# Projection phase reworked: Q/K three-part split shared between the scalar and vector engines, per-chunk load semaphores, PSUM clearing moved, and the vector engine's attention step reordered

A Trainium2 kernel in raw Bass, reviewed for correctness before it was run.

## The reference

~~~python
import numpy as np
import jax
import jax.numpy as jnp
def _softmax(x, axis=-1):
    return jax.nn.softmax(x, axis=axis)
def _gelu(x):
    return jax.nn.gelu(x, approximate=True)
def _silu(x):
    return jax.nn.silu(x)
def _sigmoid(x):
    return jax.nn.sigmoid(x)
def _layernorm(x, axis=-1, eps=1e-05):
    m = jnp.mean(x, axis=axis, keepdims=True)
    v = jnp.var(x, axis=axis, keepdims=True)
    return (x - m) / jnp.sqrt(v + eps)
def _scatter_add(tgt, idx, src, axis=0):
    return tgt.at[idx].add(src)
def _segment_sum(src, seg, n):
    return jax.ops.segment_sum(src, seg, n)
kernel_name = 'mk_flamingo_gated_d1_seqx_r8_4a3878'
def setup_inputs(seed: int=0):
    np.random.seed(seed)
    _w = jnp.asarray
    def _rec_inputs():
        import jax
        import jax.numpy as jnp
        _rk = jax.random.key(seed)
        x = -0.0002928 + 1 * jax.random.normal(jax.random.fold_in(_rk, 1), (16, 128, 128), jnp.float32)
        _lenS = 128 - jax.random.randint(jax.random.fold_in(_rk, 7), (16,), 0, max(1, 128 // 4) + 1, jnp.int32)
        _lenS2 = 128 - jax.random.randint(jax.random.fold_in(_rk, 8), (16,), 0, max(1, 128 // 4) + 1, jnp.int32)
        _ctx_1024P = jax.random.normal(jax.random.fold_in(_rk, 11), (16, 16, 128), jnp.float32)
        _ctx_1024c = jax.random.dirichlet(jax.random.fold_in(_rk, 511), 0.3 * jnp.ones((16,), jnp.float32), (16, 128))
        _ctx_1024t = jnp.einsum('bsk,bkd->bsd', _ctx_1024c, _ctx_1024P)
        _ctx_1024t = _ctx_1024t * jax.lax.rsqrt(jnp.mean(jnp.square(_ctx_1024t)) + 1e-12) * 0.953939
        ctx_1024 = -1.39393e-06 + 0.999914 * (_ctx_1024t + 0.3 * jax.random.normal(jax.random.fold_in(_rk, 611), (16, 128, 128), jnp.float32))
        _g = jax.random.normal(jax.random.fold_in(_rk, 9001), (2, 1), jnp.float32)
        _g = jnp.sign(_g) * jnp.maximum(jnp.abs(_g), 1.0) + (_g == 0) * 1.0
        g_xattn = _g[0]
        g_ffn = _g[1]
        return (x, ctx_1024, g_xattn, g_ffn)
    x, ctx_1024, g_xattn, g_ffn = _rec_inputs()
    def _L0_xattn_setup():
        import jax, jax.numpy as jnp
        import numpy as np
        D = 128
        H = 16
        HD = D // H
        SCALE = float(np.sqrt(HD))
        key = jax.random.key(seed)
        ks = jax.random.split(key, 12)
        B, T = (2, 256)
        std = 1.0 / np.sqrt(D)
        return {'query': jax.random.normal(ks[0], (B, T, D), jnp.float32), 'key_': jax.random.normal(ks[1], (B, T, D), jnp.float32), 'value': jax.random.normal(ks[2], (B, T, D), jnp.float32), 'Wq': jax.random.normal(ks[3], (D, D), jnp.float32) * std, 'bq': jax.random.normal(ks[4], (D,), jnp.float32) * std, 'Wk': jax.random.normal(ks[5], (D, D), jnp.float32) * std, 'bk': jax.random.normal(ks[6], (D,), jnp.float32) * std, 'Wv': jax.random.normal(ks[7], (D, D), jnp.float32) * std, 'bv': jax.random.normal(ks[8], (D,), jnp.float32) * std, 'Wo': jax.random.normal(ks[9], (D, D), jnp.float32) * std, 'bo': jax.random.normal(ks[10], (D,), jnp.float32) * std}
    _L0_xattn_all = _L0_xattn_setup()
    _L0_xattn_in = {k: v for k, v in _L0_xattn_all.items() if k in ('Wq', 'bq', 'Wk', 'bk', 'Wv', 'bv', 'Wo', 'bo')}
    del _L0_xattn_all
    def _L0_ffn_setup():
        import jax, jax.numpy as jnp
        import numpy as np
        B, S, D, E, K = (4, 256, 128, 8, 2)
        H = 4 * D
        key = jax.random.key(seed)
        ks = jax.random.split(key, 4)
        sc = lambda n: 1.0 / np.sqrt(n)
        return {'x': jax.random.normal(ks[0], (B, S, D), jnp.float32), 'gate_w': jax.random.normal(ks[1], (D, E), jnp.float32) * sc(D), 'gate_b': jnp.zeros((E,), jnp.float32), 'w1': jax.random.normal(ks[2], (E, D, H), jnp.float32) * sc(D), 'b1': jnp.zeros((E, H), jnp.float32), 'w2': jax.random.normal(ks[3], (E, H, D), jnp.float32) * sc(H), 'b2': jnp.zeros((E, D), jnp.float32)}
    _L0_ffn_all = _L0_ffn_setup()
    _L0_ffn_in = {k: v for k, v in _L0_ffn_all.items() if k in ('gate_w', 'gate_b', 'w1', 'b1', 'w2', 'b2')}
    del _L0_ffn_all
    return {'x': x, 'ctx_1024': ctx_1024, 'g_xattn': g_xattn, 'g_ffn': g_ffn, 'L0_xattn_Wq': _L0_xattn_in['Wq'], 'L0_xattn_bq': _L0_xattn_in['bq'], 'L0_xattn_Wk': _L0_xattn_in['Wk'], 'L0_xattn_bk': _L0_xattn_in['bk'], 'L0_xattn_Wv': _L0_xattn_in['Wv'], 'L0_xattn_bv': _L0_xattn_in['bv'], 'L0_xattn_Wo': _L0_xattn_in['Wo'], 'L0_xattn_bo': _L0_xattn_in['bo'], 'L0_ffn_gate_w': _L0_ffn_in['gate_w'], 'L0_ffn_gate_b': _L0_ffn_in['gate_b'], 'L0_ffn_w1': _L0_ffn_in['w1'], 'L0_ffn_b1': _L0_ffn_in['b1'], 'L0_ffn_w2': _L0_ffn_in['w2'], 'L0_ffn_b2': _L0_ffn_in['b2']}
def reference(x, ctx_1024, g_xattn, g_ffn, L0_xattn_Wq, L0_xattn_bq, L0_xattn_Wk, L0_xattn_bk, L0_xattn_Wv, L0_xattn_bv, L0_xattn_Wo, L0_xattn_bo, L0_ffn_gate_w, L0_ffn_gate_b, L0_ffn_w1, L0_ffn_b1, L0_ffn_w2, L0_ffn_b2):
    import jax
    import jax.numpy as jnp
    def _L0_xattn_ref(query, key_, value, Wq, bq, Wk, bk, Wv, bv, Wo, bo):
        import jax, jax.numpy as jnp
        import numpy as np
        D = 128
        H = 16
        HD = D // H
        SCALE = float(np.sqrt(HD))
        B, Tq, _ = query.shape
        Q = (query @ Wq.T + bq).reshape(B, Tq, H, HD).transpose(0, 2, 1, 3)
        K = (key_ @ Wk.T + bk).reshape(B, -1, H, HD).transpose(0, 2, 1, 3)
        V = (value @ Wv.T + bv).reshape(B, -1, H, HD).transpose(0, 2, 1, 3)
        scores = jnp.einsum('bhqd,bhkd->bhqk', Q, K) / SCALE
        attn = jax.nn.softmax(scores, axis=-1)
        ctx = jnp.einsum('bhqk,bhkd->bhqd', attn, V)
        ctx = ctx.transpose(0, 2, 1, 3).reshape(B, Tq, D)
        return ctx @ Wo.T + bo
    def _L0_ffn_ref(x, gate_w, gate_b, w1, b1, w2, b2):
        import jax, jax.numpy as jnp
        import numpy as np
        B, S, D, E, K = (4, 256, 128, 8, 2)
        H = 4 * D
        Bx, Sx, Dx = x.shape
        n_exp = w1.shape[0]
        logits = jnp.einsum('bsd,de->bse', x, gate_w) + gate_b
        scores = jax.nn.softmax(logits, axis=-1)
        topk_s, topk_i = jax.lax.top_k(scores, K)
        onehot = jax.nn.one_hot(topk_i, n_exp, dtype=scores.dtype)
        dispatch = jnp.einsum('bske,bsk->bse', onehot, topk_s)
        xf = x.reshape(-1, Dx)
        wf = dispatch.reshape(-1, n_exp)
        out = jnp.zeros_like(xf)
        for i in range(n_exp):
            wi = wf[:, i:i + 1]
            h = jax.nn.relu(xf * wi @ w1[i] + b1[i])
            y = h @ w2[i] + b2[i]
            out = jnp.where(wi > 0, y, out)
        return out.reshape(Bx, Sx, Dx)
    x = x + jnp.tanh(g_xattn[0]) * _L0_xattn_ref(_layernorm(x, axis=-1), ctx_1024, ctx_1024, L0_xattn_Wq, L0_xattn_bq, L0_xattn_Wk, L0_xattn_bk, L0_xattn_Wv, L0_xattn_bv, L0_xattn_Wo, L0_xattn_bo)
    x = x + jnp.tanh(g_ffn[0]) * _L0_ffn_ref(_layernorm(x, axis=-1), L0_ffn_gate_w, L0_ffn_gate_b, L0_ffn_w1, L0_ffn_b1, L0_ffn_w2, L0_ffn_b2)
    return x
_drawn_inputs = setup_inputs
def setup_inputs(seed=0):
    import zlib
    import numpy as np
    out = dict(_drawn_inputs(seed))
    spreads = {'L0_ffn_gate_b': (0.0, 0.1), 'L0_ffn_b1': (0.0, 0.1), 'L0_ffn_b2': (0.0, 0.1)}
    factors = {}
    for name, (base, spread) in spreads.items():
        noise = np.random.default_rng([zlib.crc32(name.encode()), seed]).standard_normal(out[name].shape)
        drawn = base * np.exp(spread * noise) if base else spread * noise
        out[name] = jnp.asarray(drawn.astype(out[name].dtype))
    for name, factor in factors.items():
        out[name] = (out[name] * factor).astype(out[name].dtype)
    return out
~~~

## The kernel before

This version passed the check below.

Parts that the change does not touch are left out, as marked.

~~~python
import numpy as np
import concourse.bass as bass
from concourse import mybir
from contextlib import ExitStack
SEQS, QLEN, D = 16, 128, 128
HEADS, HD = 16, 8
EXPERTS, HID = 8, 512
TOKENS = SEQS * QLEN
P = 128
CHUNK = 4
CT = CHUNK * QLEN
CHUNKS = SEQS // CHUNK
PAIRS = HEADS // 2
TERMS = 6
STACK = 2 * TERMS * HD
NPART = 3
VW = HD + 1
HC = HID // P
CAP = TOKENS + P
TILES = TOKENS // P + EXPERTS - 1
RW = 2 * D + 1
WROW = HID + HC * D + HC
EPS = 1e-5
FIRST_PACK = (("wq", D), ("wk", D), ("wv", D), ("ident", P), ("bq", 1), ("bk", 1))
LATE_PACK = (("wo", D), ("gate_w", EXPERTS), ("eights", EXPERTS), ("region", EXPERTS), ("upto", EXPERTS * EXPERTS),
             ("tiles_no", TILES), ("token_no", SEQS), ("b2f", D), ("my_expert", 1), ("spare", RW))
HALF_PACK = (("identb", P), ("before", P))
ROW_PACK = (("bv", D), ("one_row", P), ("bo", D), ("gate_b", EXPERTS), ("gates", 2))
TERM_PARTS = {"q": (0, 1, 2, 0, 1, 0), "k": (0, 0, 0, 1, 1, 2)}
def build(nc, io):
    fp32, bf16 = mybir.dt.float32, mybir.dt.bfloat16
    i32, u32 = mybir.dt.int32, mybir.dt.uint32
    ALU, ACT, AX = mybir.AluOpType, mybir.ActivationFunctionType, mybir.AxisListType
    ds = bass.ds
    parts_dram = {n: nc.dram_tensor(f"{n}_parts_dram", [CHUNKS, TERMS, 2, HD, PAIRS, CT], bf16, kind="Internal").ap()
                  for n in "kq"}
    rows_dram = nc.dram_tensor("rows_dram", [EXPERTS * CAP + P, RW], fp32, kind="Internal").ap()
    with ExitStack() as ctx:
        def sb(name, shape, dt=fp32):
            return ctx.enter_context(nc.sbuf_tensor(name, shape, dt))
        def sem(name):
            return ctx.enter_context(nc.semaphore(name))
# ... lines 43 to 45 left out
        def field(pack, fields, name):
            at = 0
            for n, w in fields:
                if n == name:
                    return packs[pack][:, at:at + w]
                at += w
        wq, wk, wv, ident, bq, bk = (field("first", FIRST_PACK, n) for n, _ in FIRST_PACK)
        (wo, gate_w, eights, region, upto, tiles_no, token_no, b2f, my_expert, spare) = (
            field("late", LATE_PACK, n) for n, _ in LATE_PACK)
        upto = upto.rearrange("p (e f) -> p e f", e=EXPERTS)
        token_no = token_no.bitcast(i32)
        identb, before = (field("half", HALF_PACK, n) for n, _ in HALF_PACK)
        bv, one_row, bo, gate_b, gate_in = (field("row", ROW_PACK, n) for n, _ in ROW_PACK)
        gates = sb("gates", [P, 2])
        onesb = sb("onesb", [P, P], bf16)
        x = sb("x", [P, SEQS, D])
        routed = sb("routed", [P, SEQS, RW])
        x1, xn = routed[:, :, 0:D], routed[:, :, D:2 * D]
        ctxT = sb("ctxT", [P, TOKENS])
        stats = sb("stats", [P, SEQS, 6])
        mv = sb("mv", [P, SEQS, 2])
        veps = sb("veps", [P, SEQS])
        rstd = sb("rstd", [P, SEQS])
        power = sb("power", [P, SEQS])
        xnT = sb("xnT", [P, CT])
        proj = {n: sb(f"{n}_proj", [P, CT]) for n in "kq"}
        rest = {n: sb(f"{n}_rest", [P, CT]) for n in "kq"}
        part = {n: [sb(f"{n}_part{u}", [P, NPART, CT], bf16) for u in range(2)] for n in "kq"}
        qst = sb("qst", [P, CHUNKS, 2, PAIRS, CT], bf16)
        kst = sb("kst", [STACK + 2, CHUNKS, PAIRS, CT], bf16)
        vall = sb("vall", [P, SEQS, HEADS, VW])
        smax = [sb(f"smax{u}", [P, HEADS]) for u in range(2)]
        nmax = [sb(f"nmax{u}", [P, 2, HEADS], bf16) for u in range(2)]
        nmaxT = [sb(f"nmaxT{u}", [2 * HEADS, P], bf16) for u in range(2)]
        probs = [sb(f"probs{u}", [P, HEADS, P]) for u in range(2)]
        oT = [sb(f"oT{u}", [P, CT]) for u in range(2)]
        rsum = sb("rsum", [P, HEADS])
        heads_out = sb("heads_out", [P, HEADS, HD])
# ... lines 84 to 97 left out
        tile_e, tile_r = sb("tile_e", [P, TILES]), sb("tile_r", [P, TILES])
        tab = sb("tab", [1, 2 * TILES + EXPERTS], i32)
        R = 6
        spaces = {"qst": qst[:, :, :, :, :].rearrange("p c h g t -> p (c h g t)").bitcast(fp32), "ctxT": ctxT[:, :]}
        used = {"qst": 0, "ctxT": 0}
        def take(n, place="qst"):
            used[place] += n
# ... lines 105 to 107 left out
        w1cur = [take(HID + HC) for u in range(R)]
        rows = [take(RW) for u in range(R)]
        rowsT = [take(P, "ctxT") for u in range(R)]
        hidT = [take(HC * P).rearrange("p (c t) -> p c t", c=HC) for u in range(R)]
        result = [take(D, "ctxT") for u in range(R)]
        tokens = [sb(f"tokens{u}", [P, 1], i32) for u in range(R)]
        b2r = sb("b2r", [P, D])
        b2p = sb("b2p", [P, D], bf16)
        b2m = sb("b2m", [P, D], bf16)
        pick = sb("pick", [P, TILES], bf16)
        bank = [ctx.enter_context(nc.psum_tensor(f"bank{i}", [P, CT], fp32)) for i in range(8)]
        s_w = sem("weights_loaded")
        s_xin = sem("x_loaded")
        s_cin = sem("ctx_loaded")
        s_gates = sem("gates_ready")
        s_zero = sem("stack_zeroed")
        s_ones = sem("ones_ready")
        s_kones = sem("k_ones_loaded")
        s_spare = sem("spare_stored")
        s_rstd = sem("rstd_ready")
        s_veps = sem("variance_plus_eps_ready")
        s_first = sem("first_weights_loaded")
        s_xb = sem("x_plus_bias_ready")
        s_pool = sem("pool_own_order")
        s_xn = sem("xn_ready")
        s_xt = sem("xn_transposed")
        s_xtc = sem("xnT_ready")
        s_proj = {n: sem(f"{n}_projected") for n in "kq"}
        s_evac = {n: sem(f"{n}_evacuated") for n in "kq"}
        s_part = {n: sem(f"{n}_parts_ready") for n in "kq"}
        s_store = {n: [sem(f"{n}_even_parts_stored"), sem(f"{n}_odd_parts_stored")] for n in "kq"}
        s_v = sem("v_projected")
        s_vc = sem("v_ready")
        s_stack = [sem(f"stack_{c}_loaded") for c in range(CHUNKS)]
        s_chain = sem("dve_own_order")
        s_s1 = sem("score_quarters_ready")
        s_mx = sem("maxima_quarters_taken")
        s_nm = sem("minus_max_ready")
        s_mt = sem("max_transposed")
        s_mtc = sem("max_copied")
# ... lines 148 to 184 left out
        class Order:
            def __init__(self, eng, s):
                self.eng, self.sem, self.n, self.base = eng, s, 0, 0
            def after(self, ins):
                self.n += 1
                ins.then_inc(self.sem, 1)
                self.eng.wait_ge(self.sem, self.base + self.n)
            def loop(self, i, length, since):
                self.base, self.n = since + i * length, 0
        def wait(eng, s, value):
            if not (isinstance(value, int) and value <= 0):
                eng.wait_ge(s, value)
        class Item:
            def __init__(self, n, lag, ring, i=None):
# ... lines 199 to 201 left out
                else:
                    k = n - lag
                    self.no, self.u, self.lap, self.no2 = ring * i + k, k % ring, i + k // ring, k % 2
        def pipeline(eng, items, first, ring, one_step, more=None):
            def straight(n):
                one_step(lambda lag: Item(n, lag, ring) if 0 <= n - lag < items else None)
# ... lines 208 to 217 left out
        LAG_UP, LAG_DOWN = 1, 2
        PV_BANKS = (4, 7)
        QUARTERS = 4
        EXPERTS_FIRST = 11
        assert (TILES - EXPERTS_FIRST) % R == 0 and EXPERTS_FIRST >= LAG_DOWN + R - 1
        def attention(eng, one_step, more=None):
            pipeline(eng, SEQS, LAG_OUT, CHUNK, one_step, more)
        def attention_straight(one_step, more):
            for n in range(SEQS + LAG_OUT):
                one_step(lambda lag: Item(n, lag, CHUNK) if 0 <= n - lag < SEQS else None)
                if n >= SEQS:
                    more(n - SEQS)
        def chunk(c):
            return slice(c * CHUNK, (c + 1) * CHUNK)
        def experts(eng, one_step):
            pipeline(eng, TILES, EXPERTS_FIRST, R, one_step)
        def experts_straight(one_step):
            for n in range(TILES + LAG_DOWN):
                one_step(lambda lag: Item(n, lag, R) if 0 <= n - lag < TILES else None)
        def tok(u):
            return slice(u * QLEN, (u + 1) * QLEN)
        STORES, LOADS = 3, 4
        ALL_W = 16 * 3
        def split(eng, order_after, n, c):
            to = part[n][c % 2]
            eng.wait_ge(s_evac[n], c + 1)
            wait(eng, s_part[n], c)
            order_after(eng.tensor_tensor(rest[n][:, :], proj[n][:, :], to[:, 0, :], ALU.subtract))
            order_after(eng.tensor_copy(to[:, 1, :], rest[n][:, :]))
            eng.tensor_tensor(to[:, 2, :], rest[n][:, :], to[:, 1, :], ALU.subtract).then_inc(s_part[n], 1)
        def pads(eng, parity):
            for e in range(parity, EXPERTS, 2):
                first = eng.value_load(tab[0:1, 2 * TILES + e:2 * TILES + e + 1], min_val=0, max_val=EXPERTS * CAP)
                eng.dma_start(rows_dram[ds(first, P), :], spare).then_inc(s_pad, 16)
        block = ctx.enter_context(nc.Block())
        @block.sync
        def _(sp):
            def load_x(c):
                wait(sp, s_xin, 16 * c)
                sp.dma_start(x[:, CHUNK * c:CHUNK * (c + 1), :], io["x"][:, CHUNK * c:CHUNK * (c + 1), :]).then_inc(s_xin, 16)
            for c in range(CHUNKS):
                load_x(c)
            sp.dma_start(kst[STACK:STACK + 2].rearrange("r c g t -> r (c g t)"), io["ones"]).then_inc(s_kones, 16)
            sp.wait_ge(s_kones, 16)
            def store(c):
                for n in "kq":
                    sp.wait_ge(s_part[n], c + 1)
                    terms = parts_dram[n][c].rearrange("s h d g t -> (h d g) s t")
                    for s0, s1 in ((0, 3), (3, 5), (5, 6)):
                        k = TERM_PARTS[n][s0:s1]
                        src = part[n][c % 2][:, k[0]:k[0] + len(set(k)), :]
                        if len(set(k)) < len(k):
                            src = src.to_broadcast([P, len(k), CT])
                        sp.dma_start(terms[:, s0:s1, :], src).then_inc(s_store[n][c % 2], 16)
            def load(c):
                for n in "kq":
                    sp.wait_ge(s_store[n][c % 2], 16 * STORES * (c // 2 + 1))
                    if n == "q":
                        sp.wait_ge(s_zero, c + 1)
                    for hp in range(2):
                        dst = kst[hp * TERMS * HD:(hp + 1) * TERMS * HD, c] if n == "k" else \
                            qst[hp * TERMS * HD:(hp + 1) * TERMS * HD, c, hp]
                        sp.dma_start(dst.rearrange("r g t -> r (g t)"),
                                     parts_dram[n][c, :, hp].rearrange("s d g t -> s d (g t)")).then_inc(s_stack[c], 16)
            store(0)
            store(1)
            load(0)
            sp.wait_ge(s_mrow[0], 16)
            load(1)
            store(2)
            sp.wait_ge(s_mrow[1], 16)
            load(2)
            store(3)
            sp.wait_ge(s_mrow[0], 2 * 16)
            load(3)
            sp.wait_ge(s_s1, QUARTERS * SEQS)
            sp.wait_ge(s_s2, QUARTERS * SEQS)
            for e in range(EXPERTS):
                sp.dma_start(wexp[:, e, :], io["wexp"][e * P:(e + 1) * P, :]).then_inc(s_wexp, 16)
            sp.wait_ge(s_tab, 1)
            pads(sp, 0)
            sp.wait_ge(s_pad, 16 * EXPERTS)
            sp.wait_ge(s_spare, 16)
            sp.wait_ge(s_scat, 16 * SEQS)
            def load_tile(item):
                if t := item(0):
                    first = sp.value_load(tab[0:1, ds(t.no + TILES, 1)], min_val=0, max_val=EXPERTS * CAP)
                    wait(sp, s_res, t.no - R + 1)
                    sp.dma_start(rows[t.u], rows_dram[ds(first, P), :]).then_inc(s_tile[t.u], 16)
            experts(sp, load_tile)
        @block.gpsimd
        def _(pool):
            order = Order(pool, s_pool)
            G = nc.gpsimd
            order.after(G.memset(power[:, :], -0.5))
            for c in range(CHUNKS + 1):
                if c < CHUNKS:
                    pool.wait_ge(s_veps, c + 1)
                    G.tensor_tensor(rstd[:, chunk(c)], veps[:, chunk(c)], power[:, chunk(c)], ALU.pow).then_inc(s_rstd, 1)
                if c:
                    G.memset(qst[0:STACK, c - 1].rearrange("r h g t -> r (h g t)").bitcast(u32), 0).then_inc(s_zero, 1)
            pool.wait_ge(s_gates, 1)
            pool.wait_ge(s_xin, 16 * CHUNKS)
            pool.wait_ge(s_xn, CHUNKS)
            order.after(G.tensor_tensor(bo, bo, gates[:, 0:1].to_broadcast([P, D]), ALU.mult))
            G.tensor_tensor(x[:, :, :], x[:, :, :], bo.unsqueeze(1).to_broadcast([P, SEQS, D]), ALU.add).then_inc(s_xb, 1)
            pool.dma_start(rows_dram[EXPERTS * CAP:EXPERTS * CAP + P, :], spare).then_inc(s_spare, 16)
            for c in range(CHUNKS):
                pool.wait_ge(s_veps, CHUNKS + c + 1)
                G.tensor_tensor(rstd[:, chunk(c)], veps[:, chunk(c)], power[:, chunk(c)], ALU.pow).then_inc(s_rstd, 1)
            for c in range(CHUNKS):
                pool.wait_ge(s_routed, c + 1)
                for t in range(c * CHUNK, (c + 1) * CHUNK):
                    pool.indirect_dma_start(rows_dram, bass.IndirectOffsetOnAxis(ap=rowpos[:, t:t + 1], axis=0),
                                            routed[:, t, :], None).then_inc(s_scat, 16)
            for t in range(TILES):
                pool.wait_ge(s_res, t + 1)
                pool.indirect_dma_start(io["out"], bass.IndirectOffsetOnAxis(
                    ap=tokens[t % R][:, :].bitcast(u32), axis=0), result[t % R], None,
                    bounds_check=TOKENS - 1, oob_is_err=False).then_inc(s_out[t % R], 16)
            for u in range(R):
                pool.wait_ge(s_out[u], 16 * len(range(u, TILES, R)))
        @block.scalar
        def _(act):
            act.dma_start(packs["first"][:, :], io["first"]).then_inc(s_first, 16)
            act.dma_start(ctxT[:, :], io["ctxT"]).then_inc(s_cin, 16)
            act.dma_start(packs["row"][:, :], io["row"].to_broadcast([P, packs["row"].shape[1]])).then_inc(s_w, 16)
            act.dma_start(packs["half"][:, :], io["half"]).then_inc(s_w, 16)
            act.dma_start(packs["late"][:, :], io["late"]).then_inc(s_w, 16)
            act.wait_ge(s_w, ALL_W)
            nc.scalar.activation(gates[:, :], gate_in, ACT.Tanh).then_inc(s_gates, 1)
            act.wait_ge(s_first, 16)
            for c in range(CHUNKS):
                act.wait_ge(s_xt, c + 1)
                wait(act, s_proj["q"], c)
                nc.scalar.activation(xnT[:, :], bank[0][:, :], ACT.Copy).then_inc(s_xtc, 1)
                for n, b_, bias in (("k", 1, bk), ("q", 2, bq)):
                    act.wait_ge(s_proj[n], c + 1)
                    wait(act, s_part[n], c)
                    wait(act, s_store[n][c % 2], 16 * STORES * (c // 2))
                    nc.scalar.activation(part[n][c % 2][:, 0, :], bank[b_][:, :], ACT.Identity, bias=bias)
                    nc.scalar.activation(proj[n][:, :], bank[b_][:, :], ACT.Identity, bias=bias).then_inc(s_evac[n], 1)
                if c == 0:
                    act.wait_ge(s_ones, 1)
                act.wait_ge(s_v, c + 1)
                nc.scalar.activation(vall[:, chunk(c), :, 0:HD], bank[4 + c][:, :].rearrange("p (b h d) -> p b h d", b=CHUNK, h=HEADS),
                                     ACT.Copy).then_inc(s_vc, 1)
            def one_step(item):
                m, s, o = item(LAG_MT), item(LAG_S2), item(LAG_OUT)
                for t in range(QUARTERS):
                    if t == 0 and o:
                        act.wait_ge(s_pv, o.no + 1)
                        nc.scalar.activation(oT[o.no2][:, :], bank[PV_BANKS[o.no2]][:, :], ACT.Copy).then_inc(s_ot, 1)
                    if t == 1 and m:
                        act.wait_ge(s_mt, m.no + 1)
                        wait(act, s_mrow[m.no2], 16 * (m.no // 2 if isinstance(m.no, int) else 2 * m.lap + m.u // 2))
                        nc.scalar.activation(nmaxT[m.no2][:, :], bank[6][0:2 * HEADS, 0:P // 2].bitcast(bf16), ACT.Copy)\
                          .then_inc(s_mtc, 1)
                    if t == 3 and o:
                        act.wait_ge(s_ht, o.no + 1)
                        wait(act, s_wo, o.no)
                        nc.scalar.activation(headsT[:, :], bank[6][:, 128:256], ACT.Copy).then_inc(s_htc, 1)
                    if s:
                        if t == 0:
                            wait(act, s_pv, s.no - 1)
                        act.wait_ge(s_s2, QUARTERS * s.no + t + 1)
                        nc.scalar.activation(probs[s.no2][:, 4 * t:4 * t + 4, :].rearrange("p h q -> p (h q)"),
                                             bank[2 + t % 2][:, :], ACT.Exp, scale=HD ** -0.5).then_inc(s_exp, 1)
                    if t == 1 and m:
                        act.wait_ge(s_mtc, m.no + 1)
                        act.dma_start(qst[STACK:STACK + 2, ds(m.lap, 1), :, :, tok(m.u)].rearrange("s c h g t -> s (c h g) t"),
                                      nmaxT[m.no2][:, :]).then_inc(s_mrow[m.no2], 16)
            def turned(c):
                act.wait_ge(s_rxt, c + 1)
                nc.scalar.activation(ctxT[:, c * CT:(c + 1) * CT], bank[c][:, :], ACT.Copy).then_inc(s_rxtc, 1)
            def more(n):
                if n >= 2:
# ... lines 395 to 403 left out
            def expert_step(item):
                if t := item(0):
                    act.wait_ge(s_tt, t.no + 1)
                    wait(act, s_up, t.no - R + 1)
                    nc.scalar.activation(rowsT[t.u], bank[0][:, 0:P], ACT.Copy).then_inc(s_ttc, 1)
                if k := item(LAG_UP):
                    act.wait_ge(s_up, k.no + 1)
                    wait(act, s_down, k.no - R + 1)
                    for c in range(2):
                        ins = nc.scalar.activation(hidT[k.u][:, c, :], bank[1 + k.no2][:, c * P:(c + 1) * P], ACT.Relu,
                                                   bias=w1cur[k.u][:, HID + c:HID + c + 1])
                    ins.then_inc(s_ra, 1)
            experts(act, expert_step)
        @block.vector
        def _(dve):
            order = Order(dve, s_chain)
            V = nc.vector
            V.memset(onesb[:, :], 1.0)
            V.memset(vall[:, :, :, HD:VW], 1.0)
            V.memset(chosenb[:, SEQS, :], 0.0).then_inc(s_ones, 1)
            def ln_stats(c, src):
                for b in range(c * CHUNK, (c + 1) * CHUNK):
                    ins = V.bn_stats(stats[:, b, :], src[:, b, :])
                order.after(ins)
                for b in range(c * CHUNK, (c + 1) * CHUNK):
                    ins = V.bn_aggr(mv[:, b, :], stats[:, b, :])
                order.after(ins)
                V.tensor_scalar(veps[:, chunk(c)], mv[:, chunk(c), 1], EPS, None, ALU.add).then_inc(s_veps, 1)
            def ln_rows(c, src, so_far, done):
                dve.wait_ge(s_rstd, so_far + c + 1)
                for b in range(c * CHUNK, (c + 1) * CHUNK):
                    ins = V.tensor_scalar(xn[:, b, :], src[:, b, :], mv[:, b, 0:1], rstd[:, b:b + 1], ALU.subtract, ALU.mult)
                ins.then_inc(done, 1)
            for c in range(CHUNKS + 1):
                if c < CHUNKS:
                    dve.wait_ge(s_xin, 16 * c + 16)
                    ln_stats(c, x)
                if c == 1:
                    dve.wait_ge(s_w, ALL_W)
                    V.tensor_copy(routed[:, :, 2 * D:RW].bitcast(i32).rearrange("p t o -> p (t o)"), token_no)
                if c >= 1:
                    ln_rows(c - 1, x, 0, s_xn)
                if c >= 2:
                    split(dve, order.after, "k", c - 2)
                    split(dve, order.after, "q", c - 2)
            split(dve, order.after, "k", CHUNKS - 1)
            split(dve, order.after, "q", CHUNKS - 1)
            dve.wait_ge(s_gates, 1)
            dve.wait_ge(s_vc, CHUNKS)
            V.memset(bank[4][:, :], 0.0)
            V.memset(bank[7][:, :], 0.0).then_inc(s_vc, 1)
            def one_step(item):
                m, o = item(0), item(LAG_OUT)
                for t in range(QUARTERS):
                    if t == 2 and o:
                        dve.wait_ge(s_ott, o.no + 1)
                        wide = bank[5][:, :].rearrange("p (h w) -> p h w", w=32)
                        V.reciprocal(rsum[:, :], wide[:, :, HD]).then_inc(s_rs, 1)
                        dve.wait_ge(s_rs, o.no + 1)
                        wait(dve, s_ht, o.no)
                        V.tensor_tensor(heads_out[:, :, :], wide[:, :, 0:HD],
                                        rsum[:, :].unsqueeze(2).to_broadcast([P, HEADS, HD]), ALU.mult).then_inc(s_norm, 1)
                    if m:
                        dve.wait_ge(s_s1, QUARTERS * m.no + t + 1)
                        V.reduce_max(smax[m.no2][:, :].rearrange("p (h g) -> p g h", h=2)[:, 2 * t:2 * t + 2, :],
                                     bank[t % 2][:, :].rearrange("p (g h k) -> p g h k", g=2, h=2), axis=AX.X).then_inc(s_mx, 1)
                if m:
                    wait(dve, s_mt, m.no - 1)
                    dve.wait_ge(s_mx, QUARTERS * (m.no + 1))
                    V.tensor_scalar(nmax[m.no2][:, 0, :], smax[m.no2][:, :], -1.0, None, ALU.mult).then_inc(s_nh, 1)
                    dve.wait_ge(s_nh, m.no + 1)
                    V.scalar_tensor_tensor(out=nmax[m.no2][:, 1, :], in0=smax[m.no2][:, :], scalar=-1.0,
                                           in1=nmax[m.no2][:, 0, :], op0=ALU.mult, op1=ALU.subtract).then_inc(s_nm, 1)
                if o:
                    dve.wait_ge(s_wo, o.no + 1)
                    row = ds(o.no, 1)
                    V.scalar_tensor_tensor(out=x1[:, row, :].rearrange("p a d -> p (a d)"), in0=bank[6][:, 256:256 + D],
                                           scalar=gates[:, 0:1], in1=x[:, row, :].rearrange("p a d -> p (a d)"),
                                           op0=ALU.mult, op1=ALU.add).then_inc(s_x1, 1)
            def more(n):
                if n < CHUNKS - 1:
                    dve.wait_ge(s_x1, CHUNK * (n + 1))
                    ln_stats(n, x1)
                if n >= 1:
                    ln_rows(n - 1, x1, CHUNKS, s_rxn)
            dve.wait_ge(s_xb, 1)
            attention(dve, one_step, more)
            dve.wait_ge(s_x1, SEQS)
            ln_stats(CHUNKS - 1, x1)
            ln_rows(CHUNKS - 1, x1, CHUNKS, s_rxn)
            parts3 = [slice(32 * k, 32 * k + EXPERTS) for k in range(NPART)]
            order.after(V.tensor_copy(b2p[:, :], b2f))
            order.after(V.tensor_tensor(b2r[:, :], b2f, b2p[:, :], ALU.subtract))
            order.after(V.tensor_copy(b2m[:, :], b2r[:, :]))
            V.tensor_copy(b2p[parts3[1], :], b2m[parts3[1], :])
            V.tensor_tensor(b2p[parts3[2], :], b2r[parts3[2], :], b2m[parts3[2], :], ALU.subtract).then_inc(s_b2, 1)
            E8 = [P, SEQS, EXPERTS]
            def wide(a):
                return a[:, :].unsqueeze(2).to_broadcast(E8)
            def all_rows(a):
                return a.unsqueeze(1).to_broadcast(E8)
            dve.wait_ge(s_gate, 1)
            order.after(V.tensor_tensor(logit[:, :, :], bank[4][:, 0:SEQS * EXPERTS].rearrange(
                "p (t e) -> p t e", t=SEQS), all_rows(gate_b), ALU.add))
            order.after(V.reduce_max(r1[:, :], logit[:, :, :], axis=AX.X))
            V.tensor_tensor(logit[:, :, :], logit[:, :, :], wide(r1), ALU.subtract).then_inc(s_shift, 1)
            dve.wait_ge(s_gexp, 1)
            order.after(V.reduce_sum(r1[:, :], escore[:, :, :], axis=AX.X))
# ... lines 512 to 545 left out
            for c in range(1, CHUNKS):
                weigh(c).then_inc(s_routed, 1)
            dve.wait_ge(s_routed, CHUNKS)
            order.after(V.tensor_scalar(ntiles_i[:, :], count[:, :], float(P - 1), None, ALU.add))
            order.after(V.tensor_scalar(ntiles_i[:, :], ntiles_i[:, :], 7, None, ALU.arith_shift_right))
# ... lines 551 to 554 left out
            ET = [P, TILES, EXPERTS]
# ... lines 556 to 566 left out
            V.tensor_scalar(tab[:, TILES:2 * TILES], tile_r[0:1, :], float(EXPERTS * CAP), None, ALU.min)
            V.tensor_tensor(tab[:, 2 * TILES:], region[0:1, :], count[0:1, :], ALU.add).then_inc(s_tab, 1)
            dve.wait_ge(s_wexp, 16 * EXPERTS)
            dve.wait_ge(s_tab, 1)
            def expert_step(item):
                if t := item(0):
                    e = dve.value_load(tab[0:1, ds(t.no, 1)], min_val=0, max_val=EXPERTS - 1)
                    wait(dve, s_down, t.no - R + 1)
                    wait(dve, s_rv, t.no - R + 1)
                    V.tensor_copy(w1cur[t.u], wexp[:, ds(e, 1), HC * D:WROW].rearrange("p a w -> p (a w)")).then_inc(s_w1, 1)
                if k := item(LAG_UP):
                    dve.wait_ge(s_up, k.no + 1)
                    dve.wait_ge(s_w1, k.no + 1)
                    for c in range(2, HC):
                        ins = V.tensor_scalar(hidT[k.u][:, c, :], bank[3 + k.no2][:, (c - 2) * P:(c - 1) * P],
                                              w1cur[k.u][:, HID + c:HID + c + 1], 0.0, ALU.add, ALU.max)
                    ins.then_inc(s_rv, 1)
                if d := item(LAG_DOWN):
                    dve.wait_ge(s_down, d.no + 1)
                    wait(dve, s_out[d.u], 16 * d.lap)
                    V.tensor_copy(tokens[d.u][:, :], rows[d.u][:, 2 * D:RW].bitcast(i32))
                    V.scalar_tensor_tensor(out=result[d.u], in0=bank[5 + d.no2][:, 0:D], scalar=gates[:, 1:2],
                                           in1=rows[d.u][:, 0:D], op0=ALU.mult, op1=ALU.add).then_inc(s_res, 1)
            experts(dve, expert_step)
        @block.tensor
        def _(pe):
            M = nc.tensor.matmul
            def at(view):
                return view.rearrange("r c t -> r (c t)")
            pe.wait_ge(s_first, 16)
            pe.wait_ge(s_cin, 16)
            for c in range(CHUNKS):
                wait(pe, s_evac["k"], c)
                M(bank[1][:, :], wk, ctxT[:, c * CT:(c + 1) * CT], start=True, stop=True).then_inc(s_proj["k"], 1)
                pe.wait_ge(s_xn, c + 1)
                for t in range(CHUNK):
                    ins = nc.tensor.transpose(bank[0][:, t * P:(t + 1) * P], xn[:, c * CHUNK + t, :], ident)
                ins.then_inc(s_xt, 1)
                for b in range(c * CHUNK, (c + 1) * CHUNK):
                    out = bank[4 + c][:, (b % CHUNK) * D:(b % CHUNK + 1) * D]
                    if b == 0:
                        pe.wait_ge(s_w, ALL_W)
                    M(out, ctxT[:, b * QLEN:(b + 1) * QLEN], wv, start=True, stop=False)
                    ins = M(out, one_row[0:1, :], bv[0:1, :], start=False, stop=True)
                ins.then_inc(s_v, 1)
                pe.wait_ge(s_xtc, c + 1)
                wait(pe, s_evac["q"], c)
                M(bank[2][:, :], wq, xnT[:, :], start=True, stop=True).then_inc(s_proj["q"], 1)
            pe.wait_ge(s_evac["q"], CHUNKS)
            pe.wait_ge(s_ones, 1)
            pe.wait_ge(s_vc, CHUNKS + 1)
            def one_step(item):
                q, m, s, v, o = (item(lag) for lag in (0, LAG_MT, LAG_S2, LAG_PV, LAG_OUT))
                for t in range(QUARTERS):
                    if q:
                        if t == 0 and q.u == 0:
                            pe.wait_ge(s_stack[q.lap], 16 * LOADS)
                        wait(pe, s_mx, QUARTERS * q.no + t - 1)
                        for k in range(4):
                            g, hp = 2 * t + k // 2, k % 2
# ... lines 627 to 629 left out
                    if s:
                        if t == 0:
                            pe.wait_ge(s_mrow[s.no2], 16 * ((s.no // 2 if isinstance(s.no, int) else 2 * s.lap + s.u // 2) + 1))
                        wait(pe, s_exp, QUARTERS * s.no + t - 1)
                        for k in range(2):
                            g = 2 * t + k
# ... lines 636 to 639 left out
                    if v:
                        if t == 0:
                            wait(pe, s_ot, v.no - 1)
                        pe.wait_ge(s_exp, QUARTERS * v.no + t + 1)
                        for j in range(4):
                            ins = M(bank[PV_BANKS[v.no2]][32 * j:32 * j + VW, t * P:(t + 1) * P],
# ... lines 646 to 648 left out
                    if t == 0 and m:
                        pe.wait_ge(s_nm, m.no + 1)
                        wait(pe, s_x1, m.no - (LAG_OUT - LAG_MT))
                        wait(pe, s_mtc, m.no)
                        nc.tensor.transpose(bank[6][0:2 * HEADS, 0:P // 2].bitcast(bf16),
                                            nmax[m.no2][:, :, :].rearrange("p s h -> p (s h)"), identb).then_inc(s_mt, 1)
                    if t == 1 and o:
                        pe.wait_ge(s_ot, o.no + 1)
                        wait(pe, s_norm, o.no)
                        for k in range(QUARTERS):
                            ins = nc.tensor.transpose(bank[5][:, k * P:(k + 1) * P], oT[o.no2][:, k * P:(k + 1) * P], ident)
# ... lines 660 to 702 left out
            def expert_step(item):
                if t := item(0):
                    pe.wait_ge(s_tile[t.u], 16 * (t.lap + 1))
                    wait(pe, s_ttc, t.no)
                    nc.tensor.transpose(bank[0][:, 0:P], rows[t.u][:, D:2 * D], ident).then_inc(s_tt, 1)
                if k := item(LAG_UP):
                    pe.wait_ge(s_ttc, k.no + 1)
                    pe.wait_ge(s_w1, k.no + 1)
                    wait(pe, s_ra, k.no - 1)
                    wait(pe, s_rv, k.no - 1)
                    for c in range(HC):
                        out = bank[(1 if c < 2 else 3) + k.no2][:, c % 2 * P:(c % 2 + 1) * P]
                        ins = M(out, w1cur[k.u][:, c * P:(c + 1) * P], rowsT[k.u], start=True, stop=True)
                    ins.then_inc(s_up, 1)
                if d := item(LAG_DOWN):
                    e = pe.value_load(tab[0:1, ds(d.no, 1)], min_val=0, max_val=EXPERTS - 1)
                    wait(pe, s_res, d.no - 1)
                    out = bank[5 + d.no2][:, 0:D]
                    M(out, pick[:, ds(d.no, 1)].to_broadcast([P, P]), b2p[:, :], start=True, stop=False)
# ... lines 722 to 728 left out
def kernel(x, ctx_1024, g_xattn, g_ffn, L0_xattn_Wq, L0_xattn_bq, L0_xattn_Wk, L0_xattn_bk, L0_xattn_Wv, L0_xattn_bv,
# ... lines 730 to 745 left out
    values = {
# ... lines 747 to 751 left out
        "eights": np.tile((EXPERTS - e).astype(f), (P, 1)), "region": np.tile((e * CAP).astype(f), (P, 1)),
        "upto": np.tile((e[None, :] <= e[:, None]).astype(f).reshape(1, -1), (P, 1)),
        "tiles_no": np.tile(np.arange(TILES, dtype=f), (P, 1)),
# ... lines 755 to 767 left out
    for name, v in arrays.items():
        v = np.ascontiguousarray(v)
        feed[f"in_{name}"] = v
        io[name] = nc.dram_tensor(f"in_{name}", v.shape, mybir.dt.from_np(v.dtype), kind="ExternalInput").ap()
    io["out"] = nc.dram_tensor("out", [TOKENS, D], mybir.dt.float32, kind="ExternalOutput").ap()
# ... lines 773 to 776 left out
~~~

## The change

The change shortens the path from the input loads to the first attention step. The fp32 copy `proj` is dropped. The scalar engine writes the high bf16 part from PSUM, the vector engine forms the remainder straight from PSUM, the scalar engine rounds it to the middle part, and the vector engine subtracts to get the low part. Loads of `x` and `ctxT` get semaphores per piece so that chunk 0 starts early, and the scalar engine clears the two PV banks. In attention, the `x1` update now runs before the second half of the negated maximum.

~~~diff
--- before.py
+++ after.py
@@ -67,9 +67,8 @@
         veps = sb("veps", [P, SEQS])
         rstd = sb("rstd", [P, SEQS])
         power = sb("power", [P, SEQS])
         xnT = sb("xnT", [P, CT])
-        proj = {n: sb(f"{n}_proj", [P, CT]) for n in "kq"}
         rest = {n: sb(f"{n}_rest", [P, CT]) for n in "kq"}
         part = {n: [sb(f"{n}_part{u}", [P, NPART, CT], bf16) for u in range(2)] for n in "kq"}
         qst = sb("qst", [P, CHUNKS, 2, PAIRS, CT], bf16)
         kst = sb("kst", [STACK + 2, CHUNKS, PAIRS, CT], bf16)
@@ -116,10 +115,10 @@
         b2m = sb("b2m", [P, D], bf16)
         pick = sb("pick", [P, TILES], bf16)
         bank = [ctx.enter_context(nc.psum_tensor(f"bank{i}", [P, CT], fp32)) for i in range(8)]
         s_w = sem("weights_loaded")
-        s_xin = sem("x_loaded")
-        s_cin = sem("ctx_loaded")
+        s_xin = [sem(f"x_{c}_loaded") for c in range(CHUNKS)]
+        s_cin = [sem("ctx_chunk_0_loaded"), sem("ctx_others_loaded")]
         s_gates = sem("gates_ready")
         s_zero = sem("stack_zeroed")
         s_ones = sem("ones_ready")
         s_kones = sem("k_ones_loaded")
@@ -132,9 +131,11 @@
         s_xn = sem("xn_ready")
         s_xt = sem("xn_transposed")
         s_xtc = sem("xnT_ready")
         s_proj = {n: sem(f"{n}_projected") for n in "kq"}
-        s_evac = {n: sem(f"{n}_evacuated") for n in "kq"}
+        s_high = {n: sem(f"{n}_high_part_ready") for n in "kq"}
+        s_rest = {n: sem(f"{n}_rest_ready") for n in "kq"}
+        s_mid = {n: sem(f"{n}_middle_part_ready") for n in "kq"}
         s_part = {n: sem(f"{n}_parts_ready") for n in "kq"}
         s_store = {n: [sem(f"{n}_even_parts_stored"), sem(f"{n}_odd_parts_stored")] for n in "kq"}
         s_v = sem("v_projected")
         s_vc = sem("v_ready")
@@ -237,27 +238,17 @@
         def tok(u):
             return slice(u * QLEN, (u + 1) * QLEN)
         STORES, LOADS = 3, 4
         ALL_W = 16 * 3
-        def split(eng, order_after, n, c):
-            to = part[n][c % 2]
-            eng.wait_ge(s_evac[n], c + 1)
-            wait(eng, s_part[n], c)
-            order_after(eng.tensor_tensor(rest[n][:, :], proj[n][:, :], to[:, 0, :], ALU.subtract))
-            order_after(eng.tensor_copy(to[:, 1, :], rest[n][:, :]))
-            eng.tensor_tensor(to[:, 2, :], rest[n][:, :], to[:, 1, :], ALU.subtract).then_inc(s_part[n], 1)
         def pads(eng, parity):
             for e in range(parity, EXPERTS, 2):
                 first = eng.value_load(tab[0:1, 2 * TILES + e:2 * TILES + e + 1], min_val=0, max_val=EXPERTS * CAP)
                 eng.dma_start(rows_dram[ds(first, P), :], spare).then_inc(s_pad, 16)
         block = ctx.enter_context(nc.Block())
         @block.sync
         def _(sp):
-            def load_x(c):
-                wait(sp, s_xin, 16 * c)
-                sp.dma_start(x[:, CHUNK * c:CHUNK * (c + 1), :], io["x"][:, CHUNK * c:CHUNK * (c + 1), :]).then_inc(s_xin, 16)
             for c in range(CHUNKS):
-                load_x(c)
+                sp.dma_start(x[:, chunk(c), :], io["x"][:, chunk(c), :]).then_inc(s_xin[c], 16)
             sp.dma_start(kst[STACK:STACK + 2].rearrange("r c g t -> r (c g t)"), io["ones"]).then_inc(s_kones, 16)
             sp.wait_ge(s_kones, 16)
             def store(c):
                 for n in "kq":
@@ -316,9 +307,10 @@
                     G.tensor_tensor(rstd[:, chunk(c)], veps[:, chunk(c)], power[:, chunk(c)], ALU.pow).then_inc(s_rstd, 1)
                 if c:
                     G.memset(qst[0:STACK, c - 1].rearrange("r h g t -> r (h g t)").bitcast(u32), 0).then_inc(s_zero, 1)
             pool.wait_ge(s_gates, 1)
-            pool.wait_ge(s_xin, 16 * CHUNKS)
+            for c in range(CHUNKS):
+                pool.wait_ge(s_xin[c], 16)
             pool.wait_ge(s_xn, CHUNKS)
             order.after(G.tensor_tensor(bo, bo, gates[:, 0:1].to_broadcast([P, D]), ALU.mult))
             G.tensor_tensor(x[:, :, :], x[:, :, :], bo.unsqueeze(1).to_broadcast([P, SEQS, D]), ALU.add).then_inc(s_xb, 1)
             pool.dma_start(rows_dram[EXPERTS * CAP:EXPERTS * CAP + P, :], spare).then_inc(s_spare, 16)
@@ -339,30 +331,36 @@
                 pool.wait_ge(s_out[u], 16 * len(range(u, TILES, R)))
         @block.scalar
         def _(act):
             act.dma_start(packs["first"][:, :], io["first"]).then_inc(s_first, 16)
-            act.dma_start(ctxT[:, :], io["ctxT"]).then_inc(s_cin, 16)
+            act.dma_start(ctxT[:, 0:CT], io["ctxT"][:, 0:CT]).then_inc(s_cin[0], 16)
             act.dma_start(packs["row"][:, :], io["row"].to_broadcast([P, packs["row"].shape[1]])).then_inc(s_w, 16)
+            act.dma_start(ctxT[:, CT:TOKENS], io["ctxT"][:, CT:TOKENS]).then_inc(s_cin[1], 16)
             act.dma_start(packs["half"][:, :], io["half"]).then_inc(s_w, 16)
             act.dma_start(packs["late"][:, :], io["late"]).then_inc(s_w, 16)
-            act.wait_ge(s_w, ALL_W)
-            nc.scalar.activation(gates[:, :], gate_in, ACT.Tanh).then_inc(s_gates, 1)
             act.wait_ge(s_first, 16)
             for c in range(CHUNKS):
                 act.wait_ge(s_xt, c + 1)
                 wait(act, s_proj["q"], c)
                 nc.scalar.activation(xnT[:, :], bank[0][:, :], ACT.Copy).then_inc(s_xtc, 1)
                 for n, b_, bias in (("k", 1, bk), ("q", 2, bq)):
                     act.wait_ge(s_proj[n], c + 1)
-                    wait(act, s_part[n], c)
                     wait(act, s_store[n][c % 2], 16 * STORES * (c // 2))
-                    nc.scalar.activation(part[n][c % 2][:, 0, :], bank[b_][:, :], ACT.Identity, bias=bias)
-                    nc.scalar.activation(proj[n][:, :], bank[b_][:, :], ACT.Identity, bias=bias).then_inc(s_evac[n], 1)
+                    nc.scalar.activation(part[n][c % 2][:, 0, :], bank[b_][:, :], ACT.Identity, bias=bias).then_inc(s_high[n], 1)
                 if c == 0:
+                    act.wait_ge(s_w, ALL_W)
                     act.wait_ge(s_ones, 1)
+                    nc.scalar.activation(gates[:, :], gate_in, ACT.Tanh).then_inc(s_gates, 1)
                 act.wait_ge(s_v, c + 1)
                 nc.scalar.activation(vall[:, chunk(c), :, 0:HD], bank[4 + c][:, :].rearrange("p (b h d) -> p b h d", b=CHUNK, h=HEADS),
                                      ACT.Copy).then_inc(s_vc, 1)
+                for n in "kq":
+                    act.wait_ge(s_rest[n], c + 1)
+                    nc.scalar.activation(part[n][c % 2][:, 1, :], rest[n][:, :], ACT.Copy).then_inc(s_mid[n], 1)
+            act.wait_ge(s_vc, CHUNKS)
+            for b_ in PV_BANKS:
+                nc.scalar.activation(bank[b_][:, :].rearrange("p (k d) -> p k d", k=QUARTERS),
+                                     spare[:, 0:P].unsqueeze(1).to_broadcast([P, QUARTERS, P]), ACT.Copy).then_inc(s_vc, 1)
             def one_step(item):
                 m, s, o = item(LAG_MT), item(LAG_S2), item(LAG_OUT)
                 for t in range(QUARTERS):
                     if t == 0 and o:
@@ -420,8 +418,9 @@
             V = nc.vector
             V.memset(onesb[:, :], 1.0)
             V.memset(vall[:, :, :, HD:VW], 1.0)
             V.memset(chosenb[:, SEQS, :], 0.0).then_inc(s_ones, 1)
+            dve.wait_ge(s_first, 16)
             def ln_stats(c, src):
                 for b in range(c * CHUNK, (c + 1) * CHUNK):
                     ins = V.bn_stats(stats[:, b, :], src[:, b, :])
                 order.after(ins)
@@ -433,26 +432,32 @@
                 dve.wait_ge(s_rstd, so_far + c + 1)
                 for b in range(c * CHUNK, (c + 1) * CHUNK):
                     ins = V.tensor_scalar(xn[:, b, :], src[:, b, :], mv[:, b, 0:1], rstd[:, b:b + 1], ALU.subtract, ALU.mult)
                 ins.then_inc(done, 1)
-            for c in range(CHUNKS + 1):
-                if c < CHUNKS:
-                    dve.wait_ge(s_xin, 16 * c + 16)
-                    ln_stats(c, x)
-                if c == 1:
-                    dve.wait_ge(s_w, ALL_W)
-                    V.tensor_copy(routed[:, :, 2 * D:RW].bitcast(i32).rearrange("p t o -> p (t o)"), token_no)
-                if c >= 1:
-                    ln_rows(c - 1, x, 0, s_xn)
-                if c >= 2:
-                    split(dve, order.after, "k", c - 2)
-                    split(dve, order.after, "q", c - 2)
-            split(dve, order.after, "k", CHUNKS - 1)
-            split(dve, order.after, "q", CHUNKS - 1)
+            def take_rest(n, c, b_, bias):
+                dve.wait_ge(s_high[n], c + 1)
+                wait(dve, s_mid[n], c)
+                V.scalar_tensor_tensor(out=rest[n][:, :], in0=bank[b_][:, :], scalar=bias, in1=part[n][c % 2][:, 0, :],
+                                       op0=ALU.add, op1=ALU.subtract).then_inc(s_rest[n], 1)
+            def low_part(n, c):
+                dve.wait_ge(s_mid[n], c + 1)
+                V.tensor_tensor(part[n][c % 2][:, 2, :], rest[n][:, :], part[n][c % 2][:, 1, :],
+                                ALU.subtract).then_inc(s_part[n], 1)
+            for c in range(-2, CHUNKS):
+                if c + 2 < CHUNKS:
+                    dve.wait_ge(s_xin[c + 2], 16)
+                    ln_stats(c + 2, x)
+                if c >= 0:
+                    take_rest("k", c, 1, bk)
+                    take_rest("q", c, 2, bq)
+                if c + 2 < CHUNKS:
+                    ln_rows(c + 2, x, 0, s_xn)
+                if c >= 0:
+                    low_part("k", c)
+                    low_part("q", c)
+            dve.wait_ge(s_w, ALL_W)
+            V.tensor_copy(routed[:, :, 2 * D:RW].bitcast(i32).rearrange("p t o -> p (t o)"), token_no)
             dve.wait_ge(s_gates, 1)
-            dve.wait_ge(s_vc, CHUNKS)
-            V.memset(bank[4][:, :], 0.0)
-            V.memset(bank[7][:, :], 0.0).then_inc(s_vc, 1)
             def one_step(item):
                 m, o = item(0), item(LAG_OUT)
                 for t in range(QUARTERS):
                     if t == 2 and o:
@@ -470,17 +475,18 @@
                 if m:
                     wait(dve, s_mt, m.no - 1)
                     dve.wait_ge(s_mx, QUARTERS * (m.no + 1))
                     V.tensor_scalar(nmax[m.no2][:, 0, :], smax[m.no2][:, :], -1.0, None, ALU.mult).then_inc(s_nh, 1)
-                    dve.wait_ge(s_nh, m.no + 1)
-                    V.scalar_tensor_tensor(out=nmax[m.no2][:, 1, :], in0=smax[m.no2][:, :], scalar=-1.0,
-                                           in1=nmax[m.no2][:, 0, :], op0=ALU.mult, op1=ALU.subtract).then_inc(s_nm, 1)
                 if o:
                     dve.wait_ge(s_wo, o.no + 1)
                     row = ds(o.no, 1)
                     V.scalar_tensor_tensor(out=x1[:, row, :].rearrange("p a d -> p (a d)"), in0=bank[6][:, 256:256 + D],
                                            scalar=gates[:, 0:1], in1=x[:, row, :].rearrange("p a d -> p (a d)"),
                                            op0=ALU.mult, op1=ALU.add).then_inc(s_x1, 1)
+                if m:
+                    dve.wait_ge(s_nh, m.no + 1)
+                    V.scalar_tensor_tensor(out=nmax[m.no2][:, 1, :], in0=smax[m.no2][:, :], scalar=-1.0,
+                                           in1=nmax[m.no2][:, 0, :], op0=ALU.mult, op1=ALU.subtract).then_inc(s_nm, 1)
             def more(n):
                 if n < CHUNKS - 1:
                     dve.wait_ge(s_x1, CHUNK * (n + 1))
                     ln_stats(n, x1)
@@ -593,11 +599,12 @@
             M = nc.tensor.matmul
             def at(view):
                 return view.rearrange("r c t -> r (c t)")
             pe.wait_ge(s_first, 16)
-            pe.wait_ge(s_cin, 16)
             for c in range(CHUNKS):
-                wait(pe, s_evac["k"], c)
+                wait(pe, s_rest["k"], c)
+                if c < 2:
+                    pe.wait_ge(s_cin[c], 16)
                 M(bank[1][:, :], wk, ctxT[:, c * CT:(c + 1) * CT], start=True, stop=True).then_inc(s_proj["k"], 1)
                 pe.wait_ge(s_xn, c + 1)
                 for t in range(CHUNK):
                     ins = nc.tensor.transpose(bank[0][:, t * P:(t + 1) * P], xn[:, c * CHUNK + t, :], ident)
@@ -609,13 +616,13 @@
                     M(out, ctxT[:, b * QLEN:(b + 1) * QLEN], wv, start=True, stop=False)
                     ins = M(out, one_row[0:1, :], bv[0:1, :], start=False, stop=True)
                 ins.then_inc(s_v, 1)
                 pe.wait_ge(s_xtc, c + 1)
-                wait(pe, s_evac["q"], c)
+                wait(pe, s_rest["q"], c)
                 M(bank[2][:, :], wq, xnT[:, :], start=True, stop=True).then_inc(s_proj["q"], 1)
-            pe.wait_ge(s_evac["q"], CHUNKS)
+            pe.wait_ge(s_rest["q"], CHUNKS)
             pe.wait_ge(s_ones, 1)
-            pe.wait_ge(s_vc, CHUNKS + 1)
+            pe.wait_ge(s_vc, CHUNKS + 2)
             def one_step(item):
                 q, m, s, v, o = (item(lag) for lag in (0, LAG_MT, LAG_S2, LAG_PV, LAG_OUT))
                 for t in range(QUARTERS):
                     if q:
~~~

## The check

The check is the build for the chip, then a run in the instruction-level simulator with its race detector on. The run must end, and the outputs must be finite and agree with the reference within bounds. The ways it can end:

A. it passes
B. a data race: two accesses to the same memory (SBUF, PSUM or DRAM) that nothing orders, a PSUM bank conflict among them
C. a semaphore race: a wait that different increments can meet, or an increment or clear that is not ordered with a wait and can change what the wait sees
D. deadlock or hang: instructions wait on each other for ever, whether the build finds the cycle, the simulator stops, or the run times out
E. NaN or inf turns up in an output or on the way
F. wrong values: finite, but they differ from the reference by more than the check allows
G. a read of memory that was never written or still holds another tile's data, or an access out of bounds
H. the build refuses the kernel: no space, an operand or instruction that the hardware rules do not allow, or a check of the builder such as low-precision accumulation
I. the chip stops the program with an error

## The review, before the run

**Place of least trust: `rest[n]`.** `take_rest` writes it, the scalar engine reads it for the middle part, and `low_part` reads it on the vector engine. The scalar read is fenced by `wait(dve, s_mid[n], c)`. The old `wait(eng, s_part[n], c)` is gone, so `low_part(n, c-1)` reading and `take_rest(n, c)` overwriting rest partly on vector program order.
- At c=1, `ln_stats(3)` runs between them and its `order.after` waits on the engine's own later completion.
- At c=2 and c=3 no statistics are left. `s_high[k] >= 3` implies only `s_rest >= 2`, `s_mid >= 2` and the store of chunk 0. It does not imply `s_part[k] >= 2`.
- What remains is a write after a read on one in-order engine, with another vector instruction between. The Trainium skill (VectorE: DVE Perf Modes) measures stale data for a read after a write on that engine, which is the other direction. A detector that demands a semaphore here too would report a race.

**True read-after-write edges.** `low_part` reads `rest` after `s_mid >= c+1`, and the scalar engine waited for `s_rest >= c+1` before giving that. `take_rest` reads part 0 after `s_high`. Stores wait for `s_part`, which follows both scalar writes through `s_mid`.

**`part` reuse.** At c=2 and c=3 the scalar engine waits for `16 * STORES * (c // 2)` = 48, which is three finished stores of chunk c-2. Parts 1 and 2 come later in the same chain.

**PSUM banks 1 and 2.** The scalar engine reads, then the vector engine reads after `s_high`, and PE rewrites only after `s_rest >= c`. No two engines are in one bank together. PE enters attention after `s_rest["q"] >= 4` and `s_vc >= 6`. The scalar engine reaches 6 only after seeing both remainders of chunk 3.

**PV banks 4 and 7.** The scalar engine's own `act.wait_ge(s_vc, CHUNKS)` covers its reads of V. Two clears bring the count to 4+2=6, matching `CHUNKS + 2`. `spare` sits in the late pack, covered by `ALL_W` = 48 at c=0. Only its finiteness matters, since the consumer reads `wide[:, :, 0:HD]` and column `HD`. An fp32 write to PSUM is allowed.

**Deadlock, projection.** Vector c=0 needs high parts of chunk 0. PE gives K after `s_cin[0]` and Q after `s_xtc >= 1`. The scalar engine ends c=0 on `s_rest >= 1`, which the vector engine issues before `ln_rows(2)` and `low_part`. PE at c=1 needs `s_rest["k"] >= 1` and `s_xn >= 2`, both already produced. `ln_rows(c+2)` needs `s_rstd`, and the pool engine has `s_veps` from the `ln_stats` before it. Chunks 2 and 3 repeat this. No scalar wait in this phase needs store 2 or 3, which the sync engine holds behind `s_mrow`.

**Deadlock, attention.** `x1` now waits for `s_wo(o)` before `s_nm(m)`. At step n PE waits for `s_nm` of item n-LAG_MT, issued in an earlier vector step when the lag is at least one. The lag must be at least one, because the t=0 transpose precedes the later score quarters of item n. `smax` reuse two items later is covered by the next step's waits on `s_mx` and `s_nh`.

**Loads.** Each `s_xin[c]` counts one DMA to 16, and the pool engine waits for all four. PE waits for `s_cin[1]` at c=1, which also covers chunks 2 and 3. The three packs on `s_w` are only waited for at the full 48.

**Biases and gates.** The vector engine has a new `s_first` wait before using `bk` and `bq`. `gates` still follows `s_w`, and every reader waits for `s_gates`.

**Operands.** `scalar_tensor_tensor` takes one PSUM tensor, one bf16 SBUF tensor and a [P,1] scalar, within the one-PSUM-input limit of the Trainium skill (PSUM — Partial Sum Buffer). SBUF use falls by two 2 KiB rows per partition, and eight semaphores are added.

**Numerics.** (bank + bias) is rounded to fp32 as before. The three parts are formed by the same roundings.

The same-engine reuse of `rest` is the only edge without a semaphore. In-order execution closes it.

Chances: A 0.64, B 0.21, C 0.02, D 0.05, E 0.01, F 0.03, G 0.01, H 0.02, I 0.01.

Forecast: A.

## The result

The version failed with a data race.

~~~text
RaceCondition: Single-core race (core 0)
WRITE(k_rest) without proper synchronization with prior op READ(k_rest) which is DVE instruction #62, but this WRITE is only synchronized with DVE instructions through #57.
Prior Instruction I-1304 : DVE TensorTensor wait:S[k_middle_part_ready]>=2 out=[dt.bfloat16@k_part1_set+1024:[[1536, 128], [1, 512]]] in=[dt.float32@k_rest_set:[[512, 128], [1, 512]], dt.bfloat16@k_part1_set+512:[[1536, 128], [1, 512]]] op=AluOpType.subtract  update:S[k_parts_ready]++1
Current Instruction I-1309 : DVE TensorScalarPtr wait:S[k_middle_part_ready]>=2 out=[dt.float32@k_rest_set:[[512, 128], [1, 512]]] in=[dt.float32@bank1_set:[[512, 128], [1, 512]], dt.float32@first_pack_set+513:[[514, 128], [1, 1]], dt.bfloat16@k_part0_set:[[1536, 128], [1, 512]]] op0=AluOpType.add reverse0=False op1=AluOpType.subtract reverse1=False apply_transpose=False is_tensor_scalar_addr=False is_scalar_tensor_tensor=True is_tensor_tensor_scan=False negate_second_output=False  update:S[k_rest_ready]++1
~~~

## The repair

A later version passed the same check. Against the failing version:

~~~diff
--- before.py
+++ after.py
@@ -429,19 +429,19 @@
                 order.after(ins)
                 V.tensor_scalar(veps[:, chunk(c)], mv[:, chunk(c), 1], EPS, None, ALU.add).then_inc(s_veps, 1)
             def ln_rows(c, src, so_far, done):
                 dve.wait_ge(s_rstd, so_far + c + 1)
                 for b in range(c * CHUNK, (c + 1) * CHUNK):
                     ins = V.tensor_scalar(xn[:, b, :], src[:, b, :], mv[:, b, 0:1], rstd[:, b:b + 1], ALU.subtract, ALU.mult)
                 ins.then_inc(done, 1)
             def take_rest(n, c, b_, bias):
                 dve.wait_ge(s_high[n], c + 1)
-                wait(dve, s_mid[n], c)
+                wait(dve, s_part[n], c)
                 V.scalar_tensor_tensor(out=rest[n][:, :], in0=bank[b_][:, :], scalar=bias, in1=part[n][c % 2][:, 0, :],
                                        op0=ALU.add, op1=ALU.subtract).then_inc(s_rest[n], 1)
             def low_part(n, c):
                 dve.wait_ge(s_mid[n], c + 1)
                 V.tensor_tensor(part[n][c % 2][:, 2, :], rest[n][:, :], part[n][c % 2][:, 1, :],
                                 ALU.subtract).then_inc(s_part[n], 1)
             for c in range(-2, CHUNKS):
                 if c + 2 < CHUNKS:
                     dve.wait_ge(s_xin[c + 2], 16)
~~~

## Why

The fault is the wait at the head of `take_rest`: `wait(dve, s_mid[n], c)`. `rest[n]` is a single buffer per operand and it has two readers. The scalar engine reads it for the middle part and signals `s_mid`. The vector engine reads it in `low_part` and signals `s_part`. The next write of `rest[n]` must come after both readers, and the new wait covers only the first.

At c=2 the wait asks for `s_mid["k"]` at 2. That is the value `low_part("k", 1)` itself waited for with `dve.wait_ge(s_mid[n], c + 1)`. Both instructions in the message carry `wait:S[k_middle_part_ready]>=2`, so the write's wait says nothing about whether the earlier subtraction has finished reading.

The tool's numbers can be counted out, taking only the vector engine's compute instructions and starting from 1.
- The three memsets are #1 to #3.
- Trip -2 has nine statistics instructions and four row instructions, ending at #16. Trip -1 ends at #29.
- Trip 0 has nine statistics (to #38), two `take_rest` (#39, #40), four rows (to #44) and two `low_part` (#45, #46).
- Trip 1 has nine statistics (to #55), `take_rest` for k and q (#56, #57), four rows (#58 to #61) and `low_part` for k (#62) and q (#63).
- Trip 2 has no statistics, so `take_rest("k", 2)` is #64.

The read named as #62 is therefore `low_part("k", 1)`, and the write is `take_rest("k", 2)`.

The bound #57 also follows. The write waits for `s_high["k"]` at 3. The scalar engine makes that increment in its trip 2, after its trip 1 waited for `s_rest` of q at 2, which #57 gives. The scalar engine's wait for the stores of chunk 0 reaches back only to the low parts of trip 0. Nothing on the way waits for #62.

Trip 1 escapes because `ln_stats(3)` stands between. Its second `order.after` waits for #54, which is past the low parts #45 and #46.

By the same reasoning q at c=2 lacks an edge: #65 overwrites what #63 reads. So do both operands at c=3, where the store wait reaches #63 at most and the scalar chain reaches #65, while the reads are #66 and #67. The run stopped at the first report, so these are not run.

The repair changes one line, to `wait(dve, s_part[n], c)`. `s_part[n]` reaching c means that `low_part(n, c-1)` has completed. That instruction had itself waited for `s_mid[n]` at c, so the scalar engine's read stays covered too. The increment comes from an earlier instruction of the same stream that does not depend on the waiting one, so no cycle arises. The wait is a real ordering edge on the completion of the reader. It restores the `wait(eng, s_part[n], c)` of the old `split`.

The load semaphores, the scalar engine's clearing of banks 4 and 7, the later place of the second half of the maximum and the dropped `proj` have nothing to do with the fault. The repaired version keeps them and passes. What the evidence does not settle is whether the values would have been wrong without the edge, since the failing run gave no values.

## On a chip

Nothing shown settles whether a chip would be harmed; the run shows only the checker's objection. The Trainium skill (VectorE: DVE Perf Modes) measures same-engine hazards for a read after a write, and there one intervening instruction removed the stale data. Here the hazard is a write after a read, with the q subtraction between the two, and no page measures that.

## The review in hindsight

The review found the buffer, the pair of instructions and the missing edge. It wrote that `s_high[k] >= 3` "does not imply `s_part[k] >= 2`", and that a detector demanding a semaphore "would report a race". It named the cause but chose another letter, giving B 0.21.

The step that went wrong is the last one: "The same-engine reuse of `rest` is the only edge without a semaphore. In-order execution closes it." That assumed the race detector takes program order on one engine as ordering for a write after a read. The review noted that the measured hazard runs in the opposite direction and raised what a detector might demand, but did not settle it from the code.

The printed code pointed to the answer before any run. The old `split` ran on the vector engine and held `wait(eng, s_part[n], c)` before writing `rest`. In the printed lines only that engine increments `s_part`, so the wait fences the engine against its own earlier read. The expert step does the same with `wait(dve, s_rv, t.no - R + 1)` before it overwrites `w1cur`, whose bias columns the vector engine reads. A self-wait kept in a passing kernel and swapped for another semaphore in the change deserved B.

Its treatment of the other areas agrees with the repaired version's pass.

## What to carry to other kernels

When a change splits a stage between engines and swaps one wait for another, list every reader of each reused buffer, including readers on the writing engine, and check that the waits before the next write cover every one of them. Here the check reported a write after a read on the vector engine that no semaphore wait ordered; program order alone did not count. On a semaphore that only counts up, a wait whose value the earlier reader itself already waited for proves nothing about that reader. Check every trip, because here the statistics' waits gave the edge in trip 1 and were gone in trip 2.
